# Bidirectional selective-scan fusion layer followed by a top-1 routed expert FFN

A Trainium2 kernel in raw Bass, and a series of changes to it. Each change is traced through the code, then its result is given.

Each sample's embedded tokens go through a bidirectional selective scan, and the rows then go to routed experts. A sample takes four units of `body`; in each, PE broadcasts B and C rows into the two slots of `bc_ps`, DVE forms `h_s`, scans it and writes products into the `hc` ring, and GpSimd handles the first pair of states. PE adds the twelve `SUMS` entries of a unit into `y_ps`, some in the same unit and the rest in the next, and `gate` reads `y_ps` once a sample's sums are complete. Between these steps PE projects the next sample, and the previous sample's output, through the single PSUM tile `misc`, which ACT empties, in the order of `USES`. Counting semaphores such as `hc_full`/`hc_free` and `misc_full`/`misc_free` order the engines.

## The inputs

The reference program's inputs, by name, type and shape:

~~~text
x: float32 [32, 3, 224, 224]
txt: float32 [32, 77, 192]
L0_tok_conv_w: float32 [192, 3, 16, 16]
L0_tok_conv_b: float32 [192]
L0_tok_cls_token: float32 [1, 1, 192]
L0_tok_pos_emb: float32 [1, 197, 192]
L0_attn_in_proj_w: float32 [768, 192]
L0_attn_conv_w: float32 [384, 1, 3]
L0_attn_conv_b: float32 [384]
L0_attn_x_proj_w: float32 [2, 80, 384]
L0_attn_dt_proj_w: float32 [2, 384, 48]
L0_attn_dt_proj_b: float32 [2, 384]
L0_attn_A_logs: float32 [768, 16]
L0_attn_Ds: float32 [768]
L0_attn_out_proj_w: float32 [192, 384]
L0_ffn_router_w: float32 [192, 8]
L0_ffn_router_b: float32 [8]
L0_ffn_w1: float32 [8, 192, 512]
L0_ffn_w2: float32 [8, 192, 512]
L0_ffn_w3: float32 [8, 512, 192]
~~~

## The kernel

This version passes the check below. Parts that the changes do not touch are left out, as marked.

~~~python
import concourse.bass as bass
from concourse import mybir
from contextlib import ExitStack
def early_fusion_kernel(nc: bass.Bass, patches, txt, convT, conv_bias, cls, pos, inT, dw_w, dw_b, xpT, dtT, dt_b,
                        a_logs, d_skip, outT, router_w, router_b, w1, w2, w3, out):
    f32, bf16, u32, i32 = mybir.dt.float32, mybir.dt.bfloat16, mybir.dt.uint32, mybir.dt.int32
    ALU, ACT, AX = mybir.AluOpType, mybir.ActivationFunctionType, mybir.AxisListType
    B = patches.shape[0]
    KC = patches.shape[2]
    NPOS = patches.shape[3]
    NTXT = txt.shape[1]
    D = txt.shape[2]
    DH = D // 2
    L = NPOS + NTXT
    J = outT.shape[1]
    NS = a_logs.shape[2]
    RANK = (dtT.shape[0] - 64) if dtT.shape[0] > 64 else dtT.shape[0]
    E = router_w.shape[2]
    HID = w1.shape[3]
    HC = HID // 128
    T = B * L
    EPS = 1e-5
    ROWS = [(NPOS + 1) // 2, NPOS // 2, NTXT]
    OFF = [0, ROWS[0], NPOS]
    R0 = ROWS[0]
    NT = (T + 127) // 128
    NX = (NT * 128 - E) // 128 + E
    hn_d = nc.dram_tensor("ln1_T", (B, DH, 2 * L), f32, kind="Internal").ap()
    h0_d = nc.dram_tensor("h0", (B, R0, 3 * D), f32, kind="Internal").ap()
    h1_d = nc.dram_tensor("h1", (NT * 128, D), f32, kind="Internal").ap()
    sorted_x = nc.dram_tensor("sorted_x", (NX * 128, D), f32, kind="Internal").ap()
    sorted_y = nc.dram_tensor("sorted_y", (NX * 128, D), bf16, kind="Internal").ap()
    top = ExitStack()
    with top:
        def sem(name):
            return top.enter_context(nc.semaphore(name))
        def sb(stack, name, shape, dt=f32):
            return stack.enter_context(nc.sbuf_tensor(name, shape, dt))
        def ps(stack, name, shape):
            return stack.enter_context(nc.psum_tensor(name, shape, f32))
# ... lines 41 to 50 left out
        bst = [sb(s1, f"bst{p}", [R0, 3, 6]) for p in range(2)]
        sd = [sb(s1, f"sd{p}", [R0, 6, 3]) for p in range(2)]
        rt = [sb(s1, f"rt{p}", [R0, 3]) for p in range(2)]
        ps1 = ExitStack()
        emb_ps = ps(ps1, "emb_ps", [128, 2, 2, 512])
        tr_ps = ps(ps1, "tr_ps", [128, 2, 2, 512])
        s1.close()
        ps1.close()
        HN = NS // 2
        PAIRS = HN // 2
        DP = PAIRS - 1
        ND = J * DP
        RING = 9
        s2 = ExitStack()
        inT_s = sb(s2, "inT_s", [DH, 2, 2 * J * 128])
        xpT_s = sb(s2, "xpT_s", [128, J, xpT.shape[2]])
        dtT_s = sb(s2, "dtT_s", [dtT.shape[0], J * 128])
        outT_s = sb(s2, "outT_s", [128, J, D])
        dww = sb(s2, "dww", [128, J, 3])
        dwb = sb(s2, "dwb", [128, J])
        dtb = sb(s2, "dtb", [128, 2 * J])
        alog = sb(s2, "alog", [128, 2 * J, NS])
        a_neg = sb(s2, "a_neg", [128, 2 * J, NS])
        dsk = sb(s2, "dsk", [128, 2 * J])
        dsum = sb(s2, "dsum", [128, J])
# ... lines 76 to 93 left out
        h_s = sb(s2, "h_s", [128, J, HN, L + 1])
        hc = sb(s2, "hc", [128, RING, 2, L])
        gb = sb(s2, "gb", [128, 2, L])
        gc = sb(s2, "gc", [128, 2, L])
# ... lines 98 to 150 left out
        TB = 512 // E
        NB = (NT + TB - 1) // TB
# ... lines 153 to 190 left out
        dbu = sem("dbu")
        dbu_g = sem("dbu_g")
        da_ok = sem("da_ok")
        scan_ok = sem("scan_ok")
        hc_full = sem("hc_full")
        hc_free = sem("hc_free")
        hcg_full = sem("hcg_full")
# ... lines 198 to 229 left out
        fin_ok = sem("fin_ok")
        fin_out = sem("fin_out")
        LN2_VAR = NT + 7
        PADDED = NT * 128 > T
        GROUP = 8
        W1_DMAS = 6
        W2_DMAS = 9
        W3_DMAS = 3
        ROUTE_LT = NB + 3
        ROUTE_HOT = NB + 5
        ROUTE_ALL = ROUTE_HOT + 2 + 2 * NB + 1 + E + 3 + 2 + 5 + E + 1
        block = top.enter_context(nc.Block())
        USES = [(0, "b", "x", 0, 0), (0, "d", "x", 1, 0), (0, "e", "x", 2, 0),
                (1, "a", "o", 0, 0), (1, "b", "o", 1, 0), (1, "c", "o", 2, 0), (1, "d", "z", 0, 0), (1, "e", "z", 1, 0),
                (2, "a", "dt", 0, 0), (2, "b", "bc", 0, 0), (2, "c", "bc", 0, 1),
                (2, "d", "p", 0, 0), (2, "e", "p", 1, 0), (3, "a", "p", 2, 0), (3, "b", "z", 2, 0),
                (3, "c", "p", 0, 1), (3, "e", "p", 1, 1), (3, "e", "p", 2, 1)]
        O_LAST, BC0, Z_LAST = 5, 9, 14
        SUMS = [("d", 0), ("g", 0), ("d", 1), ("d", 2), ("g", 1), ("d", 3), ("g", 2)]
        SUMS += [("d", n) for n in range(4, ND)]
        NO = 3
        NF = len(USES) - NO
        def use_count(i, n):
            o_before = sum(1 for u in USES[:n] if u[2] == "o")
            if i is None:
                return n - o_before
            if is_first(i):
                return NF + n - o_before
            if is_last(i):
                return NF + len(USES) * i - NO + o_before
            if isinstance(i, int) and i == B:
                return NF + len(USES) * (B - 1) + n
            return NF + len(USES) * i - NO + n
        def uses_at(i, unit, place):
            found = []
            for n, (a, b, kind, j, k) in enumerate(USES):
                if (a, b) == (unit, place) and not (is_first(i) if kind == "o" else is_last(i)):
                    found.append((n, kind, j, k))
            return found
        def is_first(i):
            return isinstance(i, int) and i == 0
        def is_last(i):
            return isinstance(i, int) and i == B - 1
        def front_uses():
            return [(n, kind, j, k) for n, (_, _, kind, j, k) in enumerate(USES) if kind != "o"]
        def t_of(t, n):
            return not isinstance(t, int) or 0 <= t < n
        def t_in(t):
            return t_of(t, NX)
        def in_pairs(eng, n, step):
            for t in range(2):
                step(t, t)
            with eng.Fori(1, n // 2) as g:
                for p in range(2):
                    step(2 * g + p, p)
            if n % 2:
                step(n - 1, 0)
# ... lines 287 to 296 left out
        def _(sp):
            def load_xt(i, p):
                sp.dma_start(xt[p][:, :, :], patches[i]).then_inc(xt_in[p], 16)
            def load_txt(i, p):
                sp.dma_start(h0[p][0:NTXT, 2, :], txt[i]).then_inc(txt_in[p], 16)
# ... lines 302 to 312 left out
            def store1(i, p, g):
                sp.wait_ge(xn_ok, i + 1)
                sp.dma_start(h0_d[i], h0[p][:, :, :].rearrange("r t d -> r (t d)")).then_inc(h0_out[p], 16)
                sp.wait_ge(hnT_ok, i + 1)
                sp.dma_start(hn_d[i], hnT[p][:, :, :].rearrange("r t d -> r (t d)")).then_inc(hn_out[p], 16)
# ... lines 318 to 330 left out
            for dst, src in ((inT_s, inT), (xpT_s, xpT), (dtT_s, dtT), (outT_s, outT), (dww, dw_w), (dwb, dw_b),
                             (dtb, dt_b), (alog, a_logs), (dsk, d_skip)):
                d = dst[tuple(slice(None) for _ in dst.shape)]
                sp.dma_start(d, src).then_inc(w2_in, 16)
            sp.wait_ge(zero_ok, 1)
# ... lines 336 to 339 left out
            def load_hx(i, p):
                sp.dma_start(hx[p][:, :, :].rearrange("r t d -> r (t d)"), hn_d[i]).then_inc(hx_in[p], 16)
            def load_res(i, p):
                sp.dma_start(hres[p][:, :, :].rearrange("r t d -> r (t d)"), h0_d[i]).then_inc(hres_in[p], 16)
            def store_h1(i, p, count):
                sp.wait_ge(misc_free, count)
                for t in range(3):
                    sp.dma_start(h1_d[bass.ds(L * i + OFF[t], ROWS[t])], hres[p][0:ROWS[t], t, :])\
                      .then_inc(h1_out[p], 16)
            def body(i, p, g):
                if not is_last(i):
                    if not is_first(i):
                        first = isinstance(i, int) and i == 1
                        sp.wait_ge(misc_full, use_count(None if first else i - 2, Z_LAST) + 1)
                    load_hx(i + 1, 1 - p)
                if not (isinstance(i, int) and i < 2):
                    sp.wait_ge(h1_out[p], 48 * g)
                load_res(i, p)
                if not is_first(i):
                    store_h1(i - 1, 1 - p, use_count(i, O_LAST) + 1)
            load_hx(0, 0)
            body(0, 0, 0)
# ... lines 362 to 373 left out
            for dst, src in ((rw_s, router_w), (rb_s, router_b)):
                d = dst[tuple(slice(None) for _ in dst.shape)]
                sp.dma_start(d, src).then_inc(wr_in, 16)
            h1_v = h1_d.rearrange("(t p) d -> p t d", p=128)
            for n, (a, b) in enumerate(H1_PARTS):
                sp.dma_start(xn2[:, a:b, :], h1_v[:, a:b, :]).then_inc(h1_in[n], 16)
            for dst, src in ((w1_s, w1), (w2_s, w2), (w3_s, w3)):
                d = dst[tuple(slice(None) for _ in dst.shape)]
                sp.dma_start(d, src).then_inc(w3_in, 16)
            def load_xs(t, p):
                sp.dma_start(xs[p][:, :], sorted_x[bass.ds(128 * t, 128)]).then_inc(xs_in[p], 16)
# ... lines 385 to 388 left out
            def next_xs(t, p):
                sp.wait_ge(xsT_ps, t - 1)
                load_xs(t, p)
# ... lines 392 to 408 left out
        def _(gp):
# ... lines 410 to 417 left out
                gp.wait_ge(hn_out[p], 16 * (B // 2))
                gp.wait_ge(h0_out[p], 16 * (B // 2))
            gp.memset(sel[:, :, :], 0.0).then_inc(gp_set, 1)
            for part in range(3):
                gp.wait_ge(gp_set, 3 + part)
                gp.affine_select(out=sel[:, :, :], in_=sel[:, :, :], compare_op=ALU.not_equal, fill=1.0,
                                 base=-32 * part, pattern=[[-1, 2 * NS], [0, 128]], channel_multiplier=1)\
                  .then_inc(gp_set, 1)
            for buf in (dA[0], dA[1], h_s):
                gp.memset(buf[:, :, :, 0:1], 0.0).then_inc(pads, 1)
            def split_bc(i, k, p):
                base = 4 * (2 * (0 if i is None else i + 1) + k)
                if i is not None and k == 0:
                    gp.wait_ge(dbu_g, J * (4 * i + 4))
                gp.wait_ge(misc_free, use_count(i, BC0 + k) + 1)
                hi, lo = bcs[p][32:64, k, :], bcs[p][64:96, k, :]
                gp.tensor_tensor(rest1[64:96, :], bcf[64:96, k, :], lo, ALU.subtract).then_inc(split, 1)
                gp.tensor_tensor(mid[64:96, :], bcf[64:96, k, :], lo, ALU.subtract).then_inc(split, 1)
                gp.tensor_tensor(hi, bcf[32:64, k, :], hi, ALU.subtract).then_inc(split, 1)
                gp.wait_ge(split, base + 2)
                gp.tensor_tensor(lo, rest1[64:96, :], mid[64:96, :], ALU.subtract).then_inc(split, 1)
                gp.wait_ge(split, base + 4)
            def delta_du(i, k, p):
                gp.wait_ge(sp_ln, 2 * i + k + 1)
                if not is_first(i):
                    gp.wait_ge(da_ok, 3 * (4 * (i - 1) + 2 * k + 2))
                gp.tensor_tensor(delta[:, k, :, :], relx[:, :, :], absx[:, :, :], ALU.add).then_inc(delta_ok, 1)
                gp.wait_ge(delta_ok, 2 * i + k + 1)
                gp.wait_ge(u_ok, i + 1)
                if not (isinstance(i, int) and i < 2):
                    gp.wait_ge(dbu, ND * 4 * (i - 1))
                    gp.wait_ge(dbu_g, J * 4 * (i - 1))
                gp.tensor_tensor(du[p][:, k, :, :], delta[:, k, :, :], u_s[:, :, :], ALU.mult).then_inc(du_ok, 1)
            def times_b(i, unit, p):
# ... lines 452 to 454 left out
                for j in range(J):
                    if not (isinstance(U, int) and U == 0):
                        gp.wait_ge(hcg_full, J * (U - 1) + j + 1)
                    gp.tensor_tensor(h_s[:, j, 0:2, 1:L + 1], gb[:, :, :],
                                     du[p][:, k, j:j + 1, :].to_broadcast([128, 2, L]), ALU.mult).then_inc(dbu_g, 1)
            def times_c(i, unit):
                U = 4 * i + unit
# ... lines 462 to 468 left out
            def body(i, p):
                for unit in range(4):
                    if unit == 3 and not is_last(i):
                        delta_du(i + 1, 0, 1 - p)
                    times_c(i, unit)
                    if unit < 3:
                        times_b(i, unit + 1, p)
                    elif not is_last(i):
                        times_b(i + 1, 0, 1 - p)
                        delta_du(i + 1, 1, 1 - p)
                    if unit == 2 and not is_last(i):
                        for k in range(2):
                            split_bc(i, k, 1 - p)
            for k in range(2):
                split_bc(None, k, 0)
            delta_du(0, 0, 0)
            times_b(0, 0, 0)
# ... lines 486 to 502 left out
            for t in range(NT):
                gp.indirect_dma_start(sorted_x, bass.IndirectOffsetOnAxis(ap=slot_u[:, t:t + 1], axis=0),
                                      xn2[:, t, :], None).then_inc(scat, 16)
            def store_ys(t, p):
                gp.wait_ge(ys_ok, t + 1)
                gp.dma_start(sorted_y[bass.ds(128 * t, 128)], ys[p][:, :]).then_inc(ys_out[p], 16)
# ... lines 509 to 511 left out
            for t in range(NT):
                gp.indirect_dma_start(yr[:, t, :], None, sorted_y,
                                      bass.IndirectOffsetOnAxis(ap=slot_u[:, t:t + 1], axis=0)).then_inc(yr_in, 16)
        @block.scalar
        def _(act):
            def ln1(i, p, g):
                act.wait_ge(st_chain, 11 * i + 10)
                act.activation(rt[p][:, :], sd[p][:, 4, :], ACT.Sqrt).then_inc(sqrt_ok, 1)
                act.wait_ge(tr_ok, i + 1)
                if not (isinstance(i, int) and i < 2):
                    act.wait_ge(hn_out[p], 16 * g)
                act.activation(hnT[p][:, :, :], tr_ps[0:DH, p, :, 0:L], ACT.Copy).then_inc(hnT_ok, 1)
# ... lines 524 to 531 left out
            def take(i, n, kind, j, k, p):
                count = use_count(i, n)
                nxt = 0 if i is None else i + 1
                act.wait_ge(misc_full, count + 1)
                if kind == "x":
                    if i is not None:
                        act.wait_ge(u_ok, nxt)
                    act.activation(xc[:, j, :], misc[:, 0:L], ACT.Identity, bias=dwb[:, j:j + 1],
                                   scale=dww[:, j, 1:2])
                    act.activation(xraw[:, j, :], misc[:, 0:L], ACT.Copy).then_inc(misc_free, 1)
                elif kind == "o":
                    act.activation(hres[p][0:ROWS[j], j, :], misc[0:ROWS[j], 0:D], ACT.Copy).then_inc(misc_free, 1)
                elif kind == "z":
                    if j == 0 and i is not None and not is_first(i):
                        act.wait_ge(gated, 3 * i)
                    act.activation(z_s[p][:, j, :], misc[:, 0:L], ACT.Copy).then_inc(misc_free, 1)
                elif kind == "dt":
                    act.activation(dt_in[:, :], misc[0:dtT.shape[0], 0:L], ACT.Copy).then_inc(misc_free, 1)
                elif kind == "bc":
                    if i is not None:
                        act.wait_ge(split, 4 * (2 * (nxt - 1) + k + 1))
                    act.activation(bcf[:, k, :], misc[0:96, 0:L], ACT.Copy).then_inc(bcf_ok, 1)
                    if i is not None and not is_first(i):
                        act.wait_ge(bc_full, 2 * DP * 4 * (nxt - 1))
                        act.wait_ge(g_full, 2 * 4 * (nxt - 1))
                    act.wait_ge(bcf_ok, 2 * nxt + k + 1)
                    act.activation(bcs[p][:, k, :], misc[0:96, 0:L], ACT.Copy).then_inc(misc_free, 1)
                elif kind == "p":
                    if j == 0 and not (i is None and k == 0):
                        act.wait_ge(delta_ok, 2 * nxt + k)
                    b = dtb[:, J * k + j:J * k + j + 1]
                    act.activation(absx[:, j, :], misc[:, 0:L], ACT.Abs, bias=b).then_inc(sp_exp, 1)
                    act.activation(relx[:, j, :], misc[:, 0:L], ACT.Relu, bias=b).then_inc(misc_free, 1)
                    if j == 2:
                        c = 4 * (2 * nxt + k)
                        act.wait_ge(sp_exp, c + 3)
                        act.activation(absx[:, :, :], absx[:, :, :], ACT.Exp, scale=-1.0).then_inc(sp_exp, 1)
                        act.wait_ge(sp_exp, c + 4)
                        act.wait_ge(misc_free, count + 1)
                        act.activation(absx[:, :, :], absx[:, :, :], ACT.Ln, bias=1.0).then_inc(sp_ln, 1)
            def silu(nxt, i):
                act.wait_ge(xc_ok, J * nxt + J)
                if i is not None:
                    act.wait_ge(skip_ok, nxt)
                    act.wait_ge(du_ok, 2 * nxt)
                act.activation(u_s[:, :, :], xc[:, :, :], ACT.Silu).then_inc(u_ok, 1)
                act.preload_act_table_set("natural_log_exp_and_others")
            def exps(i, unit, items):
                k, half = unit // 2, unit % 2
                v = unit % 2
                V = 4 * i + unit
                for m in items:
                    j, n = m // HN, m % HN
                    if n == 0:
                        act.wait_ge(delta_ok, 2 * i + k + 1)
                        if not (isinstance(V, int) and V < 2):
                            act.wait_ge(scan_ok, 3 * (V - 2) + j + 1)
                    a = a_neg[:, J * k + j, half * HN + n:half * HN + n + 1]
                    e = act.activation(dA[v][:, j, n, 1:L + 1], delta[:, k, j, :], ACT.Exp, scale=a)
                    if n == HN - 1:
                        e.then_inc(da_ok, 1)
            def copy_b(U):
                act.wait_ge(g_full, 2 * U + 1)
                if not (isinstance(U, int) and U == 0):
                    act.wait_ge(dbu_g, J * U)
                act.activation(gb[:, :, :], bc_ps[:, 1, :, 0:L], ACT.Copy).then_inc(g_ready, 1)
            def copy_c(U):
                act.wait_ge(g_full, 2 * U + 2)
                if not (isinstance(U, int) and U == 0):
                    act.wait_ge(hcg_full, J * U)
                act.activation(gc[:, :, :], bc_ps[:, 1, :, 0:L], ACT.Copy).then_inc(g_ready, 1)
            def body(i, p):
                for unit in range(4):
                    after, at = (i, unit + 1) if unit < 3 else (i + 1, 0)
                    none = unit == 3 and is_last(i)
                    items = [] if none else list(range(J * HN))
                    def some(n):
                        exps(after, at, items[:n])
                        del items[:n]
                    for place in "abcde":
                        for n, kind, j, k in uses_at(i, unit, place):
                            take(i, n, kind, j, k, 1 - p)
                            if unit < 3:
                                some(2)
                        if place == "a":
                            copy_c(4 * i + unit)
                        if place == "b" and not none:
                            copy_b(4 * i + unit + 1)
                        if place == "c" and unit == 1 and not is_last(i):
                            silu(i + 1, i)
                    some(J * HN)
            for n, kind, j, k in front_uses():
                if kind == "dt":
                    silu(0, None)
                take(None, n, kind, j, k, 0)
            copy_b(0)
            act.wait_ge(pads, 3)
# ... lines 629 to 639 left out
            def x2T_copy(t, p):
                act.wait_ge(tr2_ok, t + 1)
                if not (isinstance(t, int) and t < 2):
                    act.wait_ge(lg_ok, t - 1)
                act.activation(x2T[p][:, :, :], tr3[0:DH, p, 0:256].rearrange("p (a b) -> p a b", a=2),
                               ACT.Copy).then_inc(x2T_ok, 1)
# ... lines 646 to 648 left out
            def xsT_copy(t, p):
                act.wait_ge(xsT_ps, t + 1)
                if not (isinstance(t, int) and t < 2):
                    act.wait_ge(up_ok, t - 1)
                act.activation(xsT[p][:, :, :], tr3[0:DH, p, 0:256].rearrange("p (a b) -> p a b", a=2),
                               ACT.Copy).then_inc(xsT_ok, 1)
# ... lines 655 to 672 left out
        def _(pe):
# ... lines 674 to 696 left out
            def embed_pair(i, g):
                embed(i + 2, 0, g + 1)
                transpose1(i + 1, 1)
                embed(i + 3, 1, g + 1)
                transpose1(i + 2, 0)
# ... lines 702 to 705 left out
            def put(i, n, kind, j, k, p, g):
                count = use_count(i, n)
                nxt = 0 if i is None else i + 1
                if not (isinstance(count, int) and count == 0):
                    pe.wait_ge(misc_free, count)
                if kind == "x" or kind == "z":
                    if kind == "x" and j == 0:
                        pe.wait_ge(hx_in[p], 16 * g + 16)
                    c0 = 128 * j + (J * 128 if kind == "z" else 0)
                    for h in range(2):
                        mm = pe.matmul(misc[:, 0:L], inT_s[:, h, c0:c0 + 128], hx[p][:, h, :],
                                       start=(h == 0), stop=(h == 1))
                elif kind == "dt" or kind == "bc":
                    if kind == "dt":
                        pe.wait_ge(u_ok, nxt + 1)
                        c0, m = 192, dtT.shape[0]
                    else:
                        c0, m = 96 * k, 96
                    for jj in range(J):
                        mm = pe.matmul(misc[0:m, 0:L], xpT_s[:, jj, c0:c0 + m], u_s[:, jj, :],
                                       start=(jj == 0), stop=(jj == J - 1))
                elif kind == "p":
                    r = slice(64 * k, 64 * k + RANK)
                    mm = pe.matmul(misc[:, 0:L], dtT_s[r, 128 * j:128 * j + 128], dt_in[r, :], start=True, stop=True)
                elif kind == "o":
                    if j == 0:
                        pe.wait_ge(gated, 3 * i)
                        pe.wait_ge(hres_in[p], 16 * g + 16)
                    for jj in range(J):
                        mm = pe.matmul(misc[0:ROWS[j], 0:D], yg[:, jj, OFF[j]:OFF[j] + ROWS[j]], outT_s[:, jj, :],
                                       start=(jj == 0), stop=False)
                    mm = pe.matmul(misc[0:ROWS[j], 0:D], ident[0:ROWS[j], 0:ROWS[j]], hres[p][0:ROWS[j], j, :],
                                   start=False, stop=True)
                mm.then_inc(misc_full, 1)
            def broadcast(slot, p, unit, c, pair, done):
                k, half = unit // 2, unit % 2
                for m in range(2):
                    n = c * NS + half * HN + 2 * pair + m
                    mm = pe.matmul(bc_ps[:, slot, m, 0:L], sel[:, n, :], bcs[p][:, k, :], start=True, stop=True)
                mm.then_inc(done, 1)
            def add(i, unit, n):
                who, r = SUMS[n]
                U = 4 * i + unit
                if who == "d":
                    pe.wait_ge(hc_full, ND * U + r + 1)
                else:
                    pe.wait_ge(hcg_full, J * U + r + 1)
                for m in range(2):
                    x = hc[:, (ND * unit + r) % RING, m, :] if who == "d" else hcg[:, r, m, :]
                    mm = pe.matmul(y_ps[:, r % J, 0:L], ident[:, :], x, start=False,
                                   stop=unit == 3 and who == "d" and r >= ND - J and m == 1)
                mm.then_inc(hc_free if who == "d" else hcg_free, 1)
            def add_before(i, unit, first, last):
                if not (is_first(i) and unit == 0):
                    for n in range(first, last):
                        add(i if unit else i - 1, (unit - 1) % 4, n)
            def skip(i):
                if not is_first(i):
                    pe.wait_ge(gated, 3 * i)
                for j in range(J):
                    mm = pe.matmul(y_ps[:, j, 0:L], diag_d[:, j, :], u_s[:, j, :], start=True, stop=False)
                mm.then_inc(skip_ok, 1)
            def puts(i, unit, place, p, g):
                for n, kind, j, k in uses_at(i, unit, place):
                    put(i, n, kind, j, k, 1 - p, g + p - 1 if kind == "o" else g + p)
                    if (unit, kind, j) == (0, "x", 2):
                        skip(i)
            def body(i, p, g):
                for unit in range(4):
                    U = 4 * i + unit
                    first = is_first(i) and unit == 0
                    if not first:
                        pe.wait_ge(hc_full, ND * (U - 1) + 2 * J)
                    if unit % 2 == 0:
                        pe.wait_ge(split, 4 * (2 * i + unit // 2 + 1))
                    broadcast(0, p, unit, 0, 1, bc_full)
                    add_before(i, unit, 3, 5)
                    if not first:
                        pe.wait_ge(hc_full, ND * U)
                    else:
                        pe.wait_ge(g_ready, 1)
                    broadcast(1, p, unit, 0, 2, bc_full)
                    add_before(i, unit, 5, 8)
                    pe.wait_ge(dbu, ND * U + J)
                    broadcast(0, p, unit, 0, 3, bc_full)
                    puts(i, unit, "a", p, g)
                    add_before(i, unit, 8, 9)
                    pe.wait_ge(dbu, ND * U + 2 * J)
                    broadcast(1, p, unit, 1, 0, g_full)
                    puts(i, unit, "b", p, g)
                    add_before(i, unit, 9, 10)
                    pe.wait_ge(g_ready, 2 * U + 2)
                    if unit < 3:
                        broadcast(1, p, unit + 1, 0, 0, g_full)
                    elif not is_last(i):
                        pe.wait_ge(split, 4 * (2 * (i + 1) + 1))
                        broadcast(1, 1 - p, 0, 0, 0, g_full)
                    puts(i, unit, "c", p, g)
                    add_before(i, unit, 10, 11)
                    puts(i, unit, "d", p, g)
                    add_before(i, unit, 11, 12)
                    if not (unit == 3 and is_last(i)):
                        pe.wait_ge(g_ready, 2 * U + 3)
                    broadcast(1, p, unit, 1, 1, bc_full)
                    pe.wait_ge(dbu, ND * U + 3 * J)
                    broadcast(0, p, unit, 1, 2, bc_full)
                    if unit == 0 and is_last(i):
                        skip(i)
                    puts(i, unit, "e", p, g)
                    for n in range(2):
                        add(i, unit, n)
                    pe.wait_ge(hc_full, ND * U + J)
                    broadcast(1, p, unit, 1, 3, bc_full)
                    add(i, unit, 2)
            pe.wait_ge(w2_in, 16 * W2_DMAS)
            pe.wait_ge(set2, 3 + J)
            pe.wait_ge(gp_set, 6)
            pe.wait_ge(hnT_ok, B)
            for n, kind, j, k in front_uses():
                put(None, n, kind, j, k, 0, 0)
            pe.wait_ge(split, 4)
            broadcast(1, 0, 0, 0, 0, g_full)
            body(0, 0, 0)
            if B > 2:
                with pe.Fori(0, B // 2 - 1) as g:
                    body(2 * g + 1, 1, g)
                    body(2 * g + 2, 0, g + 1)
            body(B - 1, 1, B // 2 - 1)
            add_before(B, 0, 3, 12)
            for t in range(NO):
                put(B, t, "o", t, 0, 1, B // 2 - 1)
            pe.wait_ge(wr_in, 32)
            def tile2(t, p):
                if t_of(t, NT):
                    pe.wait_ge(xn2_ok, t + 1)
                    if not (isinstance(t, int) and t < 2):
                        pe.wait_ge(x2T_ok, t - 1)
                    for h in range(2):
                        mm = pe.transpose(tr3[0:DH, p, 128 * h:128 * h + 128],
                                          xn2[:, bass.ds(t, 1), DH * h:DH * h + DH].rearrange("p o d -> p (o d)"),
                                          ident[:, :])
# ... lines 847 to 865 left out
            def expert_of(t):
                return pe.value_load(texp_i[0:1, bass.ds(t, 1)], min_val=0, max_val=E - 1)
            def transpose_x(t, p, g):
                pe.wait_ge(xs_in[p], 16 * g + 16)
                if not (isinstance(t, int) and t < 2):
                    pe.wait_ge(xsT_ok, t - 1)
                for h in range(2):
                    mm = pe.transpose(tr3[0:DH, p, 128 * h:128 * h + 128], xs[p][:, DH * h:DH * h + DH], ident[:, :])
                mm.then_inc(xsT_ps, 1)
# ... lines 875 to 911 left out
        def _(dve):
# ... lines 913 to 915 left out
            for t in range(2):
                dve.tensor_tensor(posb[0:ROWS[t], t, :], posb[0:ROWS[t], t, :], emb_bias[0:ROWS[t], t, :], ALU.add)\
                   .then_inc(posb_ok, 1)
            dve.wait_ge(posb_ok, 2)
            dve.wait_ge(clear1, 4)
            def embed(i, p, g):
# ... lines 922 to 924 left out
                for t in range(2):
                    a = dve.tensor_tensor(h0[p][0:ROWS[t], t, :], emb_ps[0:ROWS[t], p, t, 0:D],
                                          posb[0:ROWS[t], t, :], ALU.add)
                a.then_inc(h0_ok, 1)
                dve.wait_ge(h0_ok, i + 1)
# ... lines 930 to 934 left out
                dve.wait_ge(st_chain, 11 * i + 3)
                dve.tensor_tensor(total, me, mo, ALU.add).then_inc(st_chain, 1)
                dve.tensor_tensor(diff, me, mo, ALU.subtract).then_inc(st_chain, 1)
                dve.tensor_tensor(sq, se, so, ALU.add).then_inc(st_chain, 1)
                dve.wait_ge(st_chain, 11 * i + 6)
                dve.tensor_scalar(mean, total, 0.5, None, ALU.mult).then_inc(st_chain, 1)
                dve.tensor_tensor(diff, diff, diff, ALU.mult).then_inc(st_chain, 1)
                dve.tensor_scalar(var, sq, 1.0 / D, EPS, ALU.mult, ALU.add).then_inc(st_chain, 1)
                dve.wait_ge(st_chain, 11 * i + 9)
                dve.scalar_tensor_tensor(var, diff, 0.25, var, ALU.mult, ALU.add).then_inc(st_chain, 1)
                dve.wait_ge(sqrt_ok, i + 1)
                dve.reciprocal(inv, rt[p][:, :]).then_inc(st_chain, 1)
# ... lines 947 to 960 left out
            dve.wait_ge(set2, 1)
            dve.tensor_scalar(a_neg[:, :, :], a_neg[:, :, :], -1.0, None, ALU.mult).then_inc(set2, 1)
            dve.tensor_tensor(dsum[:, :], dsk[:, 0:J], dsk[:, J:2 * J], ALU.add).then_inc(set2, 1)
            dve.wait_ge(set2, 3)
            dve.wait_ge(gp_set, 2)
            for j in range(J):
                dve.tensor_scalar(diag_d[:, j, :], ident[:, :], dsum[:, j:j + 1], None, ALU.mult).then_inc(set2, 1)
            dve.wait_ge(pads, 3)
            def conv(i):
                nxt = 0 if i is None else i + 1
                for j in range(J):
                    dve.wait_ge(misc_free, use_count(i, j) + 1)
                    dve.scalar_tensor_tensor(xc[:, j, 1:L], xraw[:, j, 0:L - 1], dww[:, j, 0:1], xc[:, j, 1:L],
                                             ALU.mult, ALU.add).then_inc(xc_left, 1)
                for j in range(J):
                    dve.wait_ge(xc_left, J * nxt + j + 1)
                    dve.scalar_tensor_tensor(xc[:, j, 0:L - 1], xraw[:, j, 1:L], dww[:, j, 2:3], xc[:, j, 0:L - 1],
                                             ALU.mult, ALU.add).then_inc(xc_ok, 1)
            def gate(i, p):
                dve.wait_ge(hc_free, ND * 4 * (i + 1))
                dve.wait_ge(hcg_free, J * 4 * (i + 1))
                if not is_first(i):
                    dve.wait_ge(misc_full, use_count(i, O_LAST) + 1)
                for j in range(J):
                    dve.tensor_tensor(yg[:, j, :], y_ps[:, j, 0:L], z_s[p][:, j, :], ALU.mult).then_inc(gated, 1)
            def body(i, p):
                for unit in range(4):
                    k, U = unit // 2, 4 * i + unit
                    if unit % 2 == 0:
                        dve.wait_ge(du_ok, 2 * i + k + 1)
                    for q in range(1, DP + 1):
                        if not (isinstance(U, int) and U == 0):
                            dve.wait_ge(hc_full, ND * (U - 1) + J * q)
                        dve.wait_ge(bc_full, 2 * DP * U + q)
                        for j in range(J):
                            dve.tensor_tensor(h_s[:, j, 2 * q:2 * q + 2, 1:L + 1], bc_ps[:, (q + 1) % 2, :, 0:L],
                                              du[p][:, k, j:j + 1, :].to_broadcast([128, 2, L]), ALU.mult)\
                               .then_inc(dbu, 1)
                        if unit == 1 and q == 1 and not is_last(i):
                            conv(i)
                    for j in range(J):
                        dve.wait_ge(dbu, ND * U + ND - J + j + 1)
                        dve.wait_ge(dbu_g, J * U + j + 1)
                        dve.wait_ge(da_ok, J * U + j + 1)
                        a = dA[unit % 2][:, j, :, :].rearrange("p n t -> p (n t)")
                        b = h_s[:, j, :, :].rearrange("p n t -> p (n t)")
                        if k == 1:
                            a, b = a[:, ::-1], b[:, ::-1]
                        dve.tensor_tensor_scan(b, a, b, 0.0, ALU.mult, ALU.add).then_inc(scan_ok, 1)
                        if unit == 0 and j == 1 and not is_first(i):
                            gate(i - 1, 1 - p)
                    for q in range(1, DP + 1):
                        dve.wait_ge(bc_full, 2 * DP * U + DP + q)
                        for j in range(J):
                            if q == 1:
                                dve.wait_ge(scan_ok, J * U + j + 1)
                            r = J * (q - 1) + j
                            n = ND * U + r + 1 - RING
                            if not (isinstance(n, int) and n <= 0):
                                dve.wait_ge(hc_free, n)
                            dve.tensor_tensor(hc[:, (ND * unit + r) % RING, :, :],
                                              h_s[:, j, 2 * q:2 * q + 2, 1:L + 1], bc_ps[:, q % 2, :, 0:L], ALU.mult)\
                               .then_inc(hc_full, 1)
            conv(None)
            body(0, 0)
            if B > 2:
# ... lines 1027 to 1037 left out
            def ln_step(ins):
                ins.then_inc(ln2, 1)
                ln2_count[0] += 1
                dve.wait_ge(ln2, ln2_count[0])
            dve.wait_ge(ln2, NT)
            me, se, mo, so = (bst2[:, :, c] for c in (1, 2, 4, 5))
            ln_step(dve.tensor_tensor(stat[:, 0, :], me, mo, ALU.add))
            ln_step(dve.tensor_tensor(stat[:, 1, :], me, mo, ALU.subtract))
            ln_step(dve.tensor_tensor(stat[:, 2, :], se, so, ALU.add))
            ln_step(dve.tensor_scalar(stat[:, 3, :], stat[:, 0, :], 0.5, None, ALU.mult))
            ln_step(dve.tensor_tensor(stat[:, 1, :], stat[:, 1, :], stat[:, 1, :], ALU.mult))
            ln_step(dve.tensor_scalar(stat[:, 4, :], stat[:, 2, :], 1.0 / D, EPS, ALU.mult, ALU.add))
            ln_step(dve.scalar_tensor_tensor(stat[:, 4, :], stat[:, 1, :], 0.25, stat[:, 4, :], ALU.mult, ALU.add))
            assert ln2_count[0] == LN2_VAR
            dve.wait_ge(sqrt2, 1)
# ... lines 1053 to 1058 left out
            def step(ins):
                ins.then_inc(route, 1)
                done[0] += 1
                dve.wait_ge(route, done[0])
            def over_e(x, n=NT):
                return x.unsqueeze(2).to_broadcast([128, n, E])
            dve.wait_ge(lg_ok, NT)
            dve.wait_ge(wr_in, 32)
            for n in range(NB):
                a, b = TB * n, min(TB * n + TB, NT)
                step(dve.tensor_tensor(lg[:, a:b, :], lg_ps[:, n, 0:E * (b - a)].rearrange("p (t e) -> p t e", e=E),
                                       rb_s[:, :].unsqueeze(1).to_broadcast([128, b - a, E]), ALU.add))
            step(dve.tensor_reduce(lmax[:, :], lg[:, :, :], AX.X, ALU.max))
            step(dve.tensor_tensor(lt[:, :, :], lg[:, :, :], over_e(lmax[:, :]), ALU.subtract))
# ... lines 1073 to 1079 left out
            dve.wait_ge(rexp, 1)
            step(dve.tensor_reduce(lmax[:, :], lt[:, :, :], AX.X, ALU.add))
            step(dve.reciprocal(prob[:, :], lmax[:, :]))
            dve.wait_ge(rank_ok, 1)
# ... lines 1084 to 1089 left out
            for e in range(E):
                step(dve.tensor_tensor_scan(cum[:, e, 1:NT + 1], ones[:, 0:NT], cnt[:, e, :], 0.0, ALU.mult, ALU.add))
            step(dve.tensor_scalar(tot_i[:, :], cum[:, :, NT], 127.0, None, ALU.add))
            step(dve.tensor_scalar(tot_i[:, :], tot_i[:, :], -128, None, ALU.bitwise_and))
            step(dve.tensor_copy(pad_f[:, :], tot_i[:, :]))
            step(dve.memset(ends[:, 0:1], 0.0))
            step(dve.tensor_tensor_scan(ends[:, 1:E + 1], ones[:, 0:E], pad_f[:, :], 0.0, ALU.mult, ALU.add))
            step(dve.tensor_tensor(rank_e[:, :, :], rank_e[:, :, :], cum[:, :, 0:NT].rearrange("p e t -> p t e"), ALU.add))
            step(dve.tensor_tensor(rank_e[:, :, :], rank_e[:, :, :],
# ... lines 1099 to 1122 left out
            with dve.Fori(0, NT) as t:
                x = xn2[:, bass.ds(t, 1), :].rearrange("p o d -> p (o d)")
                dve.scalar_tensor_tensor(x, yr[:, bass.ds(t, 1), :].rearrange("p o d -> p (o d)"),
                                         prob[:, bass.ds(t, 1)], x, ALU.mult, ALU.add).then_inc(fin_ok, 1)
_INS = ["patches", "txt", "convT", "conv_bias", "cls", "pos", "inT", "dw_w", "dw_b", "xpT", "dtT", "dt_b", "a_logs",
        "d_skip", "outT", "router_w", "router_b", "w1", "w2", "w3"]
def kernel(x, txt, L0_tok_conv_w, L0_tok_conv_b, L0_tok_cls_token, L0_tok_pos_emb, L0_attn_in_proj_w, L0_attn_conv_w,
# ... lines 1130 to 1134 left out
    B, C, H, W = x.shape
    D, _, P, _ = L0_tok_conv_w.shape
    n = H // P
    DH, J = D // 2, L0_attn_out_proj_w.shape[1] // 128
    R = L0_attn_dt_proj_w.shape[2]
    S = L0_attn_A_logs.shape[1]
    E, _, HID = L0_ffn_w1.shape
# ... lines 1142 to 1150 left out
    def by_block(a, *rest):
        return np.asarray(a).reshape(-1, 128, *rest).transpose(1, 0, *range(2, 2 + len(rest)))
# ... lines 1153 to 1176 left out
    for name in _INS:
        a = np.ascontiguousarray(arrays[name])
        feeds[f"in_{name}"] = a
        args.append(nc.dram_tensor(f"in_{name}", a.shape, mybir.dt.from_np(a.dtype), kind="ExternalInput").ap())
    L = n * n + 1 + txt.shape[1]
    out = nc.dram_tensor("out", (B * L, D), mybir.dt.float32, kind="ExternalOutput").ap()
# ... lines 1183 to 1186 left out
~~~

## The check

Each version is built for the chip and then run in the instruction-level simulator with its race detector on. The run must end, and the outputs must be finite and agree with the reference within bounds. A version can fail by a data race (a PSUM bank conflict among them), a semaphore race, a deadlock, NaN or inf, wrong values, a read of memory that it has not written, or a refusal by the build. The simulator fills memory that was never written with NaN and refuses most reads of bytes that still belong to an earlier tile.

## Change 1, to the kernel above

~~~diff
--- before.py
+++ after.py
@@ -239,7 +239,7 @@
         ROUTE_HOT = NB + 5
         ROUTE_ALL = ROUTE_HOT + 2 + 2 * NB + 1 + E + 3 + 2 + 5 + E + 1
         block = top.enter_context(nc.Block())
-        USES = [(0, "b", "x", 0, 0), (0, "d", "x", 1, 0), (0, "e", "x", 2, 0),
+        USES = [(0, "e", "x", 0, 0), (0, "e", "x", 1, 0), (0, "e", "x", 2, 0),
                 (1, "a", "o", 0, 0), (1, "b", "o", 1, 0), (1, "c", "o", 2, 0), (1, "d", "z", 0, 0), (1, "e", "z", 1, 0),
                 (2, "a", "dt", 0, 0), (2, "b", "bc", 0, 0), (2, "c", "bc", 0, 1),
                 (2, "d", "p", 0, 0), (2, "e", "p", 1, 0), (3, "a", "p", 2, 0), (3, "b", "z", 2, 0),
@@ -988,9 +988,9 @@
                     k, U = unit // 2, 4 * i + unit
                     if unit % 2 == 0:
                         dve.wait_ge(du_ok, 2 * i + k + 1)
+                    if not (isinstance(U, int) and U == 0):
+                        dve.wait_ge(hc_full, ND * U)
                     for q in range(1, DP + 1):
-                        if not (isinstance(U, int) and U == 0):
-                            dve.wait_ge(hc_full, ND * (U - 1) + J * q)
                         dve.wait_ge(bc_full, 2 * DP * U + q)
                         for j in range(J):
                             dve.tensor_tensor(h_s[:, j, 2 * q:2 * q + 2, 1:L + 1], bc_ps[:, (q + 1) % 2, :, 0:L],
@@ -1007,7 +1007,7 @@
                         if k == 1:
                             a, b = a[:, ::-1], b[:, ::-1]
                         dve.tensor_tensor_scan(b, a, b, 0.0, ALU.mult, ALU.add).then_inc(scan_ok, 1)
-                        if unit == 0 and j == 1 and not is_first(i):
+                        if unit == 0 and j == 0 and not is_first(i):
                             gate(i - 1, 1 - p)
                     for q in range(1, DP + 1):
                         dve.wait_ge(bc_full, 2 * DP * U + DP + q)
~~~

The change puts all three "x" uses at place "e" of unit 0, replaces the DVE's per-`q` `hc_full` wait with one wait for `ND * U`, and calls `gate` after the first scan. Two things are to be checked: whether PE can issue every add counted in `gate`'s `hc_free` and `hcg_free` waits without the later scans, and whether `h_s` pairs are overwritten only after their last read.

In unit 0 of sample `i`, U is 4i, J is 3 and ND is 9. `gate(i - 1, 1 - p)` needs `hc_free` at 36i and `hcg_free` at 12i, and now follows the scan of `j == 0`. PE's last old add is `add_before(i, unit, 11, 12)`, ahead of place "e". Up to there PE waits for `hc_full` and `hcg_full` of unit U − 1, `split`, `dbu` at 9U + 3 and 9U + 6, and `g_ready` at 2U + 2. All nine `dbu` increments precede the first scan, `copy_c` asks for `hcg_full` at 3U only, and no `put` of unit 0 stands before "e". So no scan of unit U is needed, and `skip(i)` at "e" gets its `gated`.

Pairs 1 to 3 of `h_s` are last read by the nine `hc` products, each adding 1 to `hc_full`. `dve.wait_ge(hc_full, ND * U)` passes when all nine of unit U − 1 have completed, before the first overwrite. Those products need `bc_full` at 6U and `hc_free` at 9(U − 1), both supplied by PE's unit U − 1, so the wait is met.

Verdict: it passes the check.

Result: the version passed the check.

## Change 2, on top of change 1

~~~diff
--- before.py
+++ after.py
@@ -768,7 +768,7 @@
             def puts(i, unit, place, p, g):
                 for n, kind, j, k in uses_at(i, unit, place):
                     put(i, n, kind, j, k, 1 - p, g + p - 1 if kind == "o" else g + p)
-                    if (unit, kind, j) == (0, "x", 2):
+                    if (unit, kind, j) == (0, "x", 1):
                         skip(i)
             def body(i, p, g):
                 for unit in range(4):
~~~

The change calls `skip` after the second "x" use of unit 0 instead of the third, with all three uses at place "e". Two things are to be checked: whether `skip` starts the new sums in `y_ps` only after the previous sample's adds and `gate`'s reads, and whether the `gated` wait can be met while the third "x" `put` is still to be issued.

All three "x" uses are at place "e", and `puts(i, unit, "e", p, g)` stands after `add_before(i, unit, 11, 12)`. By then PE has issued all twelve sums of the previous unit, so `hc_free` reaches 36i and `hcg_free` 12i. `skip(i)` waits for `gated` at 3i, which the three `y_ps` reads of `gate(i - 1, 1 - p)` raise as they complete; its `start=True` matmuls come after those reads. The new sample's first sums, `for n in range(2)`, are issued after `puts`, hence after `skip`.

The third "x" `put` raises `misc_full` to `use_count(i, 2) + 1`, which is 18i + 15. `gate(i - 1, 1 - p)` asks for `use_count(i - 1, O_LAST) + 1`, which is 18i. The scan before `gate` waits for `dbu`, `dbu_g` and `da_ok` of unit U; ACT issued those `exps` in the preceding unit. None of this depends on the third `put`, so `gated` arrives while PE holds in `skip`, and PE then issues that `put`.

Verdict: it passes the check.

Result: the version passed the check.

## Change 3, on top of change 2

~~~diff
--- before.py
+++ after.py
@@ -60,7 +60,7 @@
         PAIRS = HN // 2
         DP = PAIRS - 1
         ND = J * DP
-        RING = 9
+        RING = 6
         s2 = ExitStack()
         inT_s = sb(s2, "inT_s", [DH, 2, 2 * J * 128])
         xpT_s = sb(s2, "xpT_s", [128, J, xpT.shape[2]])
@@ -239,12 +239,13 @@
         ROUTE_HOT = NB + 5
         ROUTE_ALL = ROUTE_HOT + 2 + 2 * NB + 1 + E + 3 + 2 + 5 + E + 1
         block = top.enter_context(nc.Block())
-        USES = [(0, "e", "x", 0, 0), (0, "e", "x", 1, 0), (0, "e", "x", 2, 0),
-                (1, "a", "o", 0, 0), (1, "b", "o", 1, 0), (1, "c", "o", 2, 0), (1, "d", "z", 0, 0), (1, "e", "z", 1, 0),
+        USES = [(0, "d", "x", 0, 0), (0, "d", "x", 1, 0), (0, "d", "x", 2, 0),
+                (1, "a", "o", 0, 0), (1, "b", "o", 1, 0), (1, "c", "o", 2, 0), (1, "d", "z", 0, 0),
                 (2, "a", "dt", 0, 0), (2, "b", "bc", 0, 0), (2, "c", "bc", 0, 1),
-                (2, "d", "p", 0, 0), (2, "e", "p", 1, 0), (3, "a", "p", 2, 0), (3, "b", "z", 2, 0),
-                (3, "c", "p", 0, 1), (3, "e", "p", 1, 1), (3, "e", "p", 2, 1)]
-        O_LAST, BC0, Z_LAST = 5, 9, 14
+                (2, "d", "p", 0, 0), (2, "d", "p", 1, 0), (2, "d", "p", 2, 0),
+                (3, "a", "z", 1, 0), (3, "b", "z", 2, 0),
+                (3, "c", "p", 0, 1), (3, "d", "p", 1, 1), (3, "d", "p", 2, 1)]
+        O_LAST, BC0, Z_LAST = 5, 8, 14
         SUMS = [("d", 0), ("g", 0), ("d", 1), ("d", 2), ("g", 1), ("d", 3), ("g", 2)]
         SUMS += [("d", n) for n in range(4, ND)]
         NO = 3
@@ -608,7 +609,7 @@
                     def some(n):
                         exps(after, at, items[:n])
                         del items[:n]
-                    for place in "abcde":
+                    for place in "abcd":
                         for n, kind, j, k in uses_at(i, unit, place):
                             take(i, n, kind, j, k, 1 - p)
                             if unit < 3:
@@ -779,13 +780,13 @@
                     if unit % 2 == 0:
                         pe.wait_ge(split, 4 * (2 * i + unit // 2 + 1))
                     broadcast(0, p, unit, 0, 1, bc_full)
-                    add_before(i, unit, 3, 5)
+                    add_before(i, unit, 4, 6)
                     if not first:
                         pe.wait_ge(hc_full, ND * U)
                     else:
                         pe.wait_ge(g_ready, 1)
                     broadcast(1, p, unit, 0, 2, bc_full)
-                    add_before(i, unit, 5, 8)
+                    add_before(i, unit, 6, 8)
                     pe.wait_ge(dbu, ND * U + J)
                     broadcast(0, p, unit, 0, 3, bc_full)
                     puts(i, unit, "a", p, g)
@@ -801,9 +802,7 @@
                         pe.wait_ge(split, 4 * (2 * (i + 1) + 1))
                         broadcast(1, 1 - p, 0, 0, 0, g_full)
                     puts(i, unit, "c", p, g)
-                    add_before(i, unit, 10, 11)
-                    puts(i, unit, "d", p, g)
-                    add_before(i, unit, 11, 12)
+                    add_before(i, unit, 10, 12)
                     if not (unit == 3 and is_last(i)):
                         pe.wait_ge(g_ready, 2 * U + 3)
                     broadcast(1, p, unit, 1, 1, bc_full)
@@ -811,8 +810,8 @@
                     broadcast(0, p, unit, 1, 2, bc_full)
                     if unit == 0 and is_last(i):
                         skip(i)
-                    puts(i, unit, "e", p, g)
-                    for n in range(2):
+                    puts(i, unit, "d", p, g)
+                    for n in range(3):
                         add(i, unit, n)
                     pe.wait_ge(hc_full, ND * U + J)
                     broadcast(1, p, unit, 1, 3, bc_full)
@@ -831,7 +830,7 @@
                     body(2 * g + 1, 1, g)
                     body(2 * g + 2, 0, g + 1)
             body(B - 1, 1, B // 2 - 1)
-            add_before(B, 0, 3, 12)
+            add_before(B, 0, 4, 12)
             for t in range(NO):
                 put(B, t, "o", t, 0, 1, B // 2 - 1)
             pe.wait_ge(wr_in, 32)
~~~

The change shrinks `RING` to 6, folds the uses of `misc` into places "a" to "d", and redraws which sums PE adds at each point of a unit. Two things are to be checked: whether each entry of `SUMS` is added into `y_ps` exactly once per unit, and whether enough `hc` slots are released through `hc_free` before PE waits for `hc_full` at `ND * U`.

PE's unit now runs `for n in range(3)`, which adds entries 0, 1 and 2, and after the last `broadcast` runs `add(i, unit, 2)` again. The following unit starts at entry 4. Entry 2, `("d", 1)`, is added twice and entry 3, `("d", 2)`, never. In unit 0 of sample 0 the first add of d 1 raises `hc_free` to 2; the second reads slot 1 again after `broadcast(1, p, unit, 1, 3, bc_full)`.

DVE's product r = 7 of that unit writes slot 7 % 6 = 1. It waits for `hc_free` at 0 + 7 + 1 − 6 = 2 and `bc_full` at 6. Both are met by instructions that PE issues before the second read of slot 1, and no wait orders the write behind that read: DVE overwrites `hc` while PE may still read it.

At `hc_full` 9U PE has made four releases for unit U − 1 (d 0, d 1, d 1, d 3) and DVE needs three, so nothing blocks there. The missing d 2 also makes `y_ps` wrong, but the outputs are compared only at the end, after this unordered access.

Verdict: it fails with a data race.

Result: the version failed with a data race.

~~~text
RaceCondition: Single-core race (core 0)
WRITE(hc) without proper synchronization with prior op READ(hc) which is PE instruction #637, but this WRITE is only synchronized with PE instructions through #636.
Prior Instruction I-3071 :  PE Matmult wait:S[hc_full]>=2 out=[dt.float32@y_ps_set+512:[[1536, 128], [1, 274]]] in=[dt.float32@hc_set+548:[[3288, 128], [1, 274]], dt.float32@ident_set:[[128, 128], [1, 128]]] start_tensor_calc=False stop_tensor_calc=False tile_size=(128, 128) tile_position=(0, 0) 
Current Instruction I-6026 : DVE TensorTensor wait:S[hc_free]>=2 out=[dt.float32@hc_set+548:[[3288, 128], [1, 548]]] in=[dt.float32@h_s_set+3851:[[6600, 128], [275, 2], [1, 274]], dt.float32@bc_ps_set+1024:[[2048, 128], [512, 2], [1, 274]]] op=AluOpType.mult  update:S[hc_full]++1
~~~

## Change 4, on top of change 2

~~~diff
--- before.py
+++ after.py
@@ -60,7 +60,7 @@
         PAIRS = HN // 2
         DP = PAIRS - 1
         ND = J * DP
-        RING = 9
+        RING = 6
         s2 = ExitStack()
         inT_s = sb(s2, "inT_s", [DH, 2, 2 * J * 128])
         xpT_s = sb(s2, "xpT_s", [128, J, xpT.shape[2]])
@@ -239,12 +239,13 @@
         ROUTE_HOT = NB + 5
         ROUTE_ALL = ROUTE_HOT + 2 + 2 * NB + 1 + E + 3 + 2 + 5 + E + 1
         block = top.enter_context(nc.Block())
-        USES = [(0, "e", "x", 0, 0), (0, "e", "x", 1, 0), (0, "e", "x", 2, 0),
-                (1, "a", "o", 0, 0), (1, "b", "o", 1, 0), (1, "c", "o", 2, 0), (1, "d", "z", 0, 0), (1, "e", "z", 1, 0),
+        USES = [(0, "d", "x", 0, 0), (0, "d", "x", 1, 0), (0, "d", "x", 2, 0),
+                (1, "a", "o", 0, 0), (1, "b", "o", 1, 0), (1, "c", "o", 2, 0), (1, "d", "z", 0, 0),
                 (2, "a", "dt", 0, 0), (2, "b", "bc", 0, 0), (2, "c", "bc", 0, 1),
-                (2, "d", "p", 0, 0), (2, "e", "p", 1, 0), (3, "a", "p", 2, 0), (3, "b", "z", 2, 0),
-                (3, "c", "p", 0, 1), (3, "e", "p", 1, 1), (3, "e", "p", 2, 1)]
-        O_LAST, BC0, Z_LAST = 5, 9, 14
+                (2, "d", "p", 0, 0), (2, "d", "p", 1, 0), (2, "d", "p", 2, 0),
+                (3, "a", "z", 1, 0), (3, "b", "z", 2, 0),
+                (3, "c", "p", 0, 1), (3, "d", "p", 1, 1), (3, "d", "p", 2, 1)]
+        O_LAST, BC0, Z_LAST = 5, 8, 14
         SUMS = [("d", 0), ("g", 0), ("d", 1), ("d", 2), ("g", 1), ("d", 3), ("g", 2)]
         SUMS += [("d", n) for n in range(4, ND)]
         NO = 3
@@ -608,7 +609,7 @@
                     def some(n):
                         exps(after, at, items[:n])
                         del items[:n]
-                    for place in "abcde":
+                    for place in "abcd":
                         for n, kind, j, k in uses_at(i, unit, place):
                             take(i, n, kind, j, k, 1 - p)
                             if unit < 3:
@@ -779,13 +780,13 @@
                     if unit % 2 == 0:
                         pe.wait_ge(split, 4 * (2 * i + unit // 2 + 1))
                     broadcast(0, p, unit, 0, 1, bc_full)
-                    add_before(i, unit, 3, 5)
+                    add_before(i, unit, 4, 6)
                     if not first:
                         pe.wait_ge(hc_full, ND * U)
                     else:
                         pe.wait_ge(g_ready, 1)
                     broadcast(1, p, unit, 0, 2, bc_full)
-                    add_before(i, unit, 5, 8)
+                    add_before(i, unit, 6, 8)
                     pe.wait_ge(dbu, ND * U + J)
                     broadcast(0, p, unit, 0, 3, bc_full)
                     puts(i, unit, "a", p, g)
@@ -801,9 +802,7 @@
                         pe.wait_ge(split, 4 * (2 * (i + 1) + 1))
                         broadcast(1, 1 - p, 0, 0, 0, g_full)
                     puts(i, unit, "c", p, g)
-                    add_before(i, unit, 10, 11)
-                    puts(i, unit, "d", p, g)
-                    add_before(i, unit, 11, 12)
+                    add_before(i, unit, 10, 12)
                     if not (unit == 3 and is_last(i)):
                         pe.wait_ge(g_ready, 2 * U + 3)
                     broadcast(1, p, unit, 1, 1, bc_full)
@@ -811,12 +810,12 @@
                     broadcast(0, p, unit, 1, 2, bc_full)
                     if unit == 0 and is_last(i):
                         skip(i)
-                    puts(i, unit, "e", p, g)
-                    for n in range(2):
+                    puts(i, unit, "d", p, g)
+                    for n in range(3):
                         add(i, unit, n)
                     pe.wait_ge(hc_full, ND * U + J)
                     broadcast(1, p, unit, 1, 3, bc_full)
-                    add(i, unit, 2)
+                    add(i, unit, 3)
             pe.wait_ge(w2_in, 16 * W2_DMAS)
             pe.wait_ge(set2, 3 + J)
             pe.wait_ge(gp_set, 6)
@@ -831,7 +830,7 @@
                     body(2 * g + 1, 1, g)
                     body(2 * g + 2, 0, g + 1)
             body(B - 1, 1, B // 2 - 1)
-            add_before(B, 0, 3, 12)
+            add_before(B, 0, 4, 12)
             for t in range(NO):
                 put(B, t, "o", t, 0, 1, B // 2 - 1)
             pe.wait_ge(wr_in, 32)
~~~

The change shrinks `RING` to 6, folds the uses of `misc` into places "a" to "d", and has PE add four sums within their own unit and the rest in the next. Two things are to be checked: whether `hc_free` lets the DVE finish a unit's products before PE's `hc_full` wait for `ND * U`, and whether `O_LAST`, `BC0` and `Z_LAST` index the intended entries of `USES`.

PE's own unit adds entries 0 to 2 and 3; the next unit adds 4–5, 6–7, 8, 9 and 10–11, and `add_before(B, 0, 4, 12)` serves the last unit. Each of the twelve entries is added once, with d 0 to d 8 in rising order, so release m of `hc_free` frees product m. Product r of unit U waits for release 9U + r − 5, the previous holder of its slot; 36 products a sample are a multiple of 6, so `(ND * unit + r) % RING` stays in step. Before PE waits for `hc_full` at 9U it has issued d 0 to d 3 of unit U − 1, making 9(U − 1) + 4 releases. The last product of that unit needs 9(U − 1) + 3, so it proceeds.

In `USES`, entries 3 to 5 are "o", 8 and 9 are "bc", and 14 is the third "z"; `O_LAST` 5, `BC0` 8 and `Z_LAST` 14 fit. No use remains at "e", and PE's `puts` and ACT's `"abcd"` walk the same list. `skip` at "d" follows `add_before(i, unit, 10, 12)`, so `gate` has all its releases.

Verdict: it passes the check.

Result: the version passed the check.

## Change 5, on top of change 2

~~~diff
--- before.py
+++ after.py
@@ -60,7 +60,7 @@
         PAIRS = HN // 2
         DP = PAIRS - 1
         ND = J * DP
-        RING = 9
+        RING = 6
         s2 = ExitStack()
         inT_s = sb(s2, "inT_s", [DH, 2, 2 * J * 128])
         xpT_s = sb(s2, "xpT_s", [128, J, xpT.shape[2]])
@@ -239,12 +239,13 @@
         ROUTE_HOT = NB + 5
         ROUTE_ALL = ROUTE_HOT + 2 + 2 * NB + 1 + E + 3 + 2 + 5 + E + 1
         block = top.enter_context(nc.Block())
-        USES = [(0, "e", "x", 0, 0), (0, "e", "x", 1, 0), (0, "e", "x", 2, 0),
-                (1, "a", "o", 0, 0), (1, "b", "o", 1, 0), (1, "c", "o", 2, 0), (1, "d", "z", 0, 0), (1, "e", "z", 1, 0),
+        USES = [(0, "d", "x", 0, 0), (0, "d", "x", 1, 0), (0, "d", "x", 2, 0),
+                (1, "a", "o", 0, 0), (1, "b", "o", 1, 0), (1, "c", "o", 2, 0), (1, "d", "z", 0, 0),
                 (2, "a", "dt", 0, 0), (2, "b", "bc", 0, 0), (2, "c", "bc", 0, 1),
-                (2, "d", "p", 0, 0), (2, "e", "p", 1, 0), (3, "a", "p", 2, 0), (3, "b", "z", 2, 0),
-                (3, "c", "p", 0, 1), (3, "e", "p", 1, 1), (3, "e", "p", 2, 1)]
-        O_LAST, BC0, Z_LAST = 5, 9, 14
+                (2, "d", "p", 0, 0), (2, "d", "p", 1, 0), (2, "d", "p", 2, 0),
+                (3, "a", "z", 1, 0), (3, "b", "z", 2, 0),
+                (3, "c", "p", 0, 1), (3, "d", "p", 1, 1), (3, "d", "p", 2, 1)]
+        O_LAST, BC0, Z_LAST = 5, 8, 14
         SUMS = [("d", 0), ("g", 0), ("d", 1), ("d", 2), ("g", 1), ("d", 3), ("g", 2)]
         SUMS += [("d", n) for n in range(4, ND)]
         NO = 3
@@ -608,7 +609,7 @@
                     def some(n):
                         exps(after, at, items[:n])
                         del items[:n]
-                    for place in "abcde":
+                    for place in "abcd":
                         for n, kind, j, k in uses_at(i, unit, place):
                             take(i, n, kind, j, k, 1 - p)
                             if unit < 3:
@@ -779,7 +780,7 @@
                     if unit % 2 == 0:
                         pe.wait_ge(split, 4 * (2 * i + unit // 2 + 1))
                     broadcast(0, p, unit, 0, 1, bc_full)
-                    add_before(i, unit, 3, 5)
+                    add_before(i, unit, 4, 6)
                     if not first:
                         pe.wait_ge(hc_full, ND * U)
                     else:
@@ -801,9 +802,7 @@
                         pe.wait_ge(split, 4 * (2 * (i + 1) + 1))
                         broadcast(1, 1 - p, 0, 0, 0, g_full)
                     puts(i, unit, "c", p, g)
-                    add_before(i, unit, 10, 11)
-                    puts(i, unit, "d", p, g)
-                    add_before(i, unit, 11, 12)
+                    add_before(i, unit, 10, 12)
                     if not (unit == 3 and is_last(i)):
                         pe.wait_ge(g_ready, 2 * U + 3)
                     broadcast(1, p, unit, 1, 1, bc_full)
@@ -811,12 +810,12 @@
                     broadcast(0, p, unit, 1, 2, bc_full)
                     if unit == 0 and is_last(i):
                         skip(i)
-                    puts(i, unit, "e", p, g)
-                    for n in range(2):
+                    puts(i, unit, "d", p, g)
+                    for n in range(3):
                         add(i, unit, n)
                     pe.wait_ge(hc_full, ND * U + J)
                     broadcast(1, p, unit, 1, 3, bc_full)
-                    add(i, unit, 2)
+                    add(i, unit, 3)
             pe.wait_ge(w2_in, 16 * W2_DMAS)
             pe.wait_ge(set2, 3 + J)
             pe.wait_ge(gp_set, 6)
@@ -831,7 +830,7 @@
                     body(2 * g + 1, 1, g)
                     body(2 * g + 2, 0, g + 1)
             body(B - 1, 1, B // 2 - 1)
-            add_before(B, 0, 3, 12)
+            add_before(B, 0, 4, 12)
             for t in range(NO):
                 put(B, t, "o", t, 0, 1, B // 2 - 1)
             pe.wait_ge(wr_in, 32)
~~~

The change shrinks `RING` to 6, folds the uses of `misc` into places "a" to "d", and moves some of PE's adds, with the second `add_before` of a unit left as printed. Two things are to be checked: whether the ranges given to `add` and `add_before` cover each entry of `SUMS` exactly once per unit, and whether `hc_free` counts only the first release of each `hc` slot.

PE's own unit adds entries 0 to 3. In the next unit the first call is `add_before(i, unit, 4, 6)`, entries 4 and 5, and the second is `add_before(i, unit, 5, 8)`, entries 5, 6 and 7. Entry 5, `("d", 3)`, is added twice, so every unit but the last makes ten releases for nine products.

`hc_free` is a plain count. Unit 0's d 0 to d 2 make 3; in unit 1 the two adds of d 3 make 5 and d 4 to d 8 make 10. Unit 1's own d 0 and d 1 then make 12. Product r = 8 of unit 1 writes slot 17 % 6 = 5 and waits for `hc_free` at 9 + 8 + 1 − 6 = 12, meant to be the release of d 2, the product held in slot 5. PE adds d 2 only after `broadcast(1, p, unit, 1, 3, bc_full)`; that broadcast raises `bc_full` to 12, the write's other wait. Both waits can pass before PE has read slot 5, so DVE overwrites `hc` unordered.

Earlier slot reuse is held behind PE's reads by `bc_full`, or in unit 0 by `hc_free`, which is still exact there. The doubled d 3 also spoils `y_ps`, but values are compared only at the end.

Verdict: it fails with a data race.

Result: the version failed with a data race.

~~~text
RaceCondition: Single-core race (core 0)
WRITE(hc) without proper synchronization with prior op READ(hc) which is PE instruction #681, but this WRITE is only synchronized with PE instructions through #680.
Prior Instruction I-3137 :  PE Matmult wait:S[hc_full]>=12 out=[dt.float32@y_ps_set+1024:[[1536, 128], [1, 274]]] in=[dt.float32@hc_set+2740:[[3288, 128], [1, 274]], dt.float32@ident_set:[[128, 128], [1, 128]]] start_tensor_calc=False stop_tensor_calc=False tile_size=(128, 128) tile_position=(0, 0) 
Current Instruction I-6134 : DVE TensorTensor wait:S[hc_free]>=12 out=[dt.float32@hc_set+2740:[[3288, 128], [1, 548]]] in=[dt.float32@h_s_set+6051:[[6600, 128], [275, 2], [1, 274]], dt.float32@bc_ps_set+1024:[[2048, 128], [512, 2], [1, 274]]] op=AluOpType.mult  update:S[hc_full]++1
~~~
